# A change to a kernel

A Trainium2 kernel in Tile. Each change is traced through the code before it is run; then its result is given, and at the end why.

## The inputs

From the reference program:

~~~python
kernel_name = 'mk_adj_preln_d4_adj_128_52b722'
~~~

The reference program's inputs, by name, type and shape:

~~~text
x: float32 [3327, 128]
adj: float32 [3327, 3327]
L0_gnn_Wq: float32 [1024, 128]
L0_gnn_Wk: float32 [1024, 128]
L0_gnn_Wv: float32 [1024, 128]
L0_gnn_Wo: float32 [128, 1024]
L1_gnn_embed: float32 [128, 128]
L1_gnn_layer: float32 [256, 128]
L1_gnn_embed_bias: float32 [128]
L1_gnn_layer_bias: float32 [128]
L2_gnn_weight: float32 [128, 128]
L2_gnn_bias: float32 [128]
L3_gnn_W_in: float32 [128, 128]
L3_gnn_W_out: float32 [128, 128]
~~~

## The kernel

This version passes the check below. Parts that the changes do not touch are left out, as marked.

~~~python
from collections import deque
from contextlib import ExitStack
import concourse.bass as bass
import concourse.tile as tile
from concourse import mybir
from concourse._compat import with_exitstack
from concourse.bass import ds
from concourse.masks import make_identity
F32 = mybir.dt.float32
F32R = mybir.dt.float32r
I32 = mybir.dt.int32
AF = mybir.ActivationFunctionType
ALU = mybir.AluOpType
AX = mybir.AxisListType
PSUM = bass.MemoryType.PSUM
DRAM = bass.MemoryType.DRAM
P = 128
N = 3327
D = 128
H = 8
HD = D * H
NT = 26
NP = NT * P
NQ = NT // 2
KW = NP // 4
# ... lines 26 to 31 left out
NG = HEADS // 4
# ... lines 33 to 41 left out
LN_EPS = 1e-5
L1_EPS = 1e-7
L1_MAX_TANH = 1.0 - 1e-6
L2_MIN_NORM = 1e-15
# ... lines 46 to 51 left out
def pieces(m):
    return [(0, 112), (112, m)] if m == P - 1 else [(0, m)]
# ... lines 54 to 58 left out
def gnn_kernel(ctx: ExitStack, tc: tile.TileContext, x, adj, Wq, Wk, Wv, Wo, embed, layer,
# ... lines 60 to 62 left out
    const = ctx.enter_context(tc.tile_pool(name="const", bufs=1))
    ident = const.tile([P, P], F32, name="ident")
# ... lines 65 to 77 left out
    def load_x(pool):
        xs = pool.tile([P, NT, D], F32, name="xs")
        nc.vector.memset(xs[96:P, NT - 1, :], 0.0)
        for p0, p1 in pieces(P - 1):
# ... lines 82 to 86 left out
    def evac(o, i, scale=None):
# ... lines 88 to 101 left out
    class Small:
        def __init__(self, pool, pre):
            self.pool, self.pre, self.n = pool, pre, 0
        def new(self):
            self.n += 1
            return self.pool.tile([P, NT], F32, name=f"{self.pre}{self.n}")
        def tt(self, a, b, op):
            o = self.new()
            nc.vector.tensor_tensor(o, a, b, op=op)
            return o
        def mul(self, a, b):
            return self.tt(a, b, ALU.mult)
        def add(self, a, b):
            return self.tt(a, b, ALU.add)
        def ts(self, a, s1, op0, s2=None, op1=None):
            o = self.new()
            if op1 is None:
                nc.vector.tensor_scalar(o, a, s1, None, op0=op0)
            else:
                nc.vector.tensor_scalar(o, a, s1, s2, op0=op0, op1=op1)
            return o
        def recip(self, a):
            o = self.new()
            nc.vector.reciprocal(o, a)
            return o
        def div(self, a, b):
            return self.mul(a, self.recip(b))
        def act(self, a, f, scale=1.0):
            o = self.new()
            nc.scalar.activation(o, a, f, scale=scale)
            return o
        def fused(self, a, s, op0, b, op1):
            o = self.new()
            nc.vector.scalar_tensor_tensor(o, a, s, b, op0=op0, op1=op1)
            return o
        def sqrt(self, a):
            v = self.ts(a, 1e-30, ALU.max)
            s = self.act(v, AF.Sqrt, 0.25)
            return self.fused(self.div(v, s), 0.25, ALU.mult, s, ALU.add)
        def artanh(self, a, top):
            v = self.ts(a, top, ALU.min)
            v2 = self.mul(v, v)
            r = self.fused(v, 1.0, ALU.add, self.recip(self.ts(v, -1.0, ALU.mult, 1.0, ALU.add)), ALU.mult)
            g = self.act(r, AF.Ln)
            s = self.ts(v2, 1.0 / 13.0, ALU.mult)
            for k in (11.0, 9.0, 7.0, 5.0, 3.0):
                s = self.fused(s, 1.0 / k, ALU.add, v2, ALU.mult)
            s = self.fused(s, 1.0, ALU.add, v, ALU.mult)
            small = self.ts(v, 0.25, ALU.is_lt)
            d = self.fused(g, -0.5, ALU.mult, s, ALU.add)
            return self.fused(g, 0.5, ALU.mult, self.mul(small, d), ALU.add)
    def sumsq(sm, a, tmp):
        nc.scalar.activation(tmp, a, AF.Square)
        o = sm.new()
        nc.vector.tensor_reduce(o, tmp, axis=AX.X, op=ALU.add)
        return o
    def normed(sm, xs, h, tmp):
        s = sm.new()
        nc.vector.tensor_reduce(s, xs, axis=AX.X, op=ALU.add)
        mean = sm.ts(s, 1.0 / D, ALU.mult)
        nc.vector.tensor_tensor(h, xs, over_d(mean), op=ALU.subtract)
        var = sm.ts(sumsq(sm, h, tmp), 1.0 / D, ALU.mult, LN_EPS, ALU.add)
        r = sm.recip(sm.sqrt(var))
        nc.vector.tensor_tensor(h, h, over_d(r), op=ALU.mult)
        nc.vector.tensor_scalar(h, h, 0.0, None, op0=ALU.max)
    def transposed(psum, src, dst):
        for c in range(7):
            ps = psum.tile([P, 4, P], F32, name="ps_t")
            ts = tiles_of(c)
            for t in ts:
                nc.tensor.transpose(ps[:, t - 4 * c, :], src[:, t, :], ident)
            evac(dst[:, ts[0] * P:(ts[-1] + 1) * P],
                 ps[:, :len(ts), :].rearrange("p a b -> p (a b)"))
    def weight_T(pool, psum, w, name, order=None, scale=None):
        k = w.shape[0] // P
        raw = pool.tile([P, k, P], F32, name="w_raw", bufs=2)
        nc.sync.dma_start(raw, w.rearrange("(k p) d -> p k d", p=P))
        wt = pool.tile([P, k * P], F32, name=name)
        for k0 in range(0, k, 4):
            m = min(4, k - k0)
            ps = psum.tile([P, 4, P], F32, name="ps_t")
            for i in range(m):
                nc.tensor.transpose(ps[:, i, :], raw[:, k0 + i, :], ident)
            full = ps[:, :m, :].rearrange("p a b -> p (a b)")
            if order == "by element":
                i0, n = k0 * P // H, m * P // H
                evac(wt.rearrange("f (e i) -> f i e", e=H)[:, i0:i0 + n, :],
                     full.rearrange("f (i e) -> f i e", e=H), scale)
            else:
                evac(wt[:, k0 * P:(k0 + m) * P], full, scale)
        return wt
    def places(tensor, t0, nt, n_el, offset=0):
        return bass.AP(tensor=tensor.tensor, offset=tensor.offset + offset + t0 * P,
                       ap=[[NT * P, P], [GP, n_el], [1, nt * P]])
    class Square:
# ... lines 197 to 200 left out
        def load(self, j):
            if j == 0:
                self.cols = self.pool.tile([P, NT, P], F32, name="cols")
            self.rows = self.pool.tile([P, KW], F32, name="rows")
            n0 = self.s * P + 32 * j
            m = min(32, N - n0)
            if m < 32:
                nc.gpsimd.memset(self.rows, 0.0)
            for i in range(4):
                w = KW - (i == 3)
                nc.sync.dma_start(self.rows[32 * i:32 * i + m, :w], adj[n0:n0 + m, i * KW:i * KW + w])
            nc.gpsimd.memset(self.rows[96:P, KW - 1:KW], NOTHING)
        def turn(self, j, half):
            t0 = half * NQ
            nc.vector.transpose(self.cols[:, t0:t0 + NQ, 32 * j:32 * j + 32],
                                self.rows.rearrange("p (x t) -> p t x", t=NT)[:, t0:t0 + NQ, :])
        def largest(self, j):
            nc.vector.tensor_reduce(self.rm[:, j:j + 1], self.rows, axis=AX.X, op=ALU.max)
# ... lines 219 to 224 left out
        def back(self):
            self.four = self.small.tile([P, 4], F32, name=f"four{self.s % 4}")
            nc.sync.dma_start(self.four, rowmax_d[:, self.s * P:(self.s + 1) * P].rearrange("i p -> p i"))
        def finish(self):
            b = self.small.tile([P, 1], F32, name=f"b{self.s % 4}")
            nc.vector.tensor_reduce(b, self.four, axis=AX.X, op=ALU.max)
            nc.vector.tensor_tensor(b, b, bmax[:, self.s:self.s + 1], op=ALU.add)
# ... lines 232 to 241 left out
    def head_rows(tensor):
        return bass.AP(tensor=tensor.tensor, offset=tensor.offset, ap=[[N, HEADS], [1, N]])
    with tc.tile_pool(name="a1", bufs=1) as a1, tc.tile_pool(name="a2", bufs=2) as a2, \
            tc.tile_pool(name="a4", bufs=4) as a4, tc.tile_pool(name="a_t", bufs=1) as a_t, \
            tc.tile_pool(name="a_ps", bufs=6, space=PSUM) as a_ps, \
            tc.tile_pool(name="c_ps", bufs=1, space=PSUM) as c_ps:
        xs = load_x(a1)
        w_t = {"q": weight_T(a1, a_ps, Wq, "wq", "by element", HALF_SCALE),
               "k": weight_T(a1, a_ps, Wk, "wk", "by element"), "v": weight_T(a1, a_ps, Wv, "wv")}
        h = a1.tile([P, NT, D], F32, name="h")
        tmp = a1.tile([P, NT, D], F32, name="tmp")
        hT = a1.tile([P, NP], F32, name="hT")
        normed(Small(a1, "s"), xs, h, tmp)
        transposed(a_ps, h, hT)
        ends = a1.tile([H + 1, P], F32, name="ends")
        nc.vector.memset(ends, 1.0)
        nc.vector.memset(ends[:H], 0.0)
        nc.gpsimd.dma_start(oT_d[:, GN:GN + P], ends)
        def projected(s, t, b):
            ps = a_ps.tile([P, 4 * P], F32, name="ps_t")
            nc.tensor.matmul(ps, hT[:, t * P:(t + 1) * P], w_t[s][:, b * 512:(b + 1) * 512], start=True, stop=True)
            return ps
        bounds = []
        for t0 in range(0, NT, 2):
            for s in "kq":
                st = {i: a2.tile([P, H, 2 * P], F32R if s == "q" else F32, name=f"st_{s}{i}")
                      for i in range(2 if s == "q" else 1)}
                n2 = a2.tile([P, 2, P], F32, name=f"n2{s}")
                for i in range(2):
                    t = t0 + i
                    sq = a4.tile([P, H, P], F32, name="sq")
                    for b in range(2):
                        ps = projected(s, t, b)
                        by_e = ps.rearrange("p (e i) -> p e i", e=4)
                        part = (slice(None), slice(4 * b, 4 * b + 4), slice(i * P, (i + 1) * P))
                        if s == "k":
                            nc.vector.tensor_copy(st[0][part], by_e)
                        else:
                            nc.scalar.copy(st[0][part], by_e)
                            nc.vector.tensor_tensor(st[1][part], by_e, st[0][part].bitcast(F32), op=ALU.subtract)
                        nc.scalar.activation(sq[:, 4 * b:4 * b + 4, :], by_e, AF.Square)
                    for m in (4, 2, 1):
                        nc.gpsimd.tensor_tensor(n2[:, i:i + 1, :] if m == 1 else sq[:, 0:m, :],
                                                sq[:, 0:m, :], sq[:, m:2 * m, :], op=ALU.add)
                if s == "k":
                    nc.sync.dma_start(places(kraw_d, t0, 2, H), st[0])
                for half in range(2) if s == "q" else ():
                    nc.sync.dma_start(places(qS_d, t0, 2, H, half * H * GP), st[half].bitcast(F32))
                nc.gpsimd.dma_start(bass.AP(tensor=n2_d[s].tensor, offset=n2_d[s].offset + t0 * P,
                                            ap=[[NT * P, P], [1, 2 * P]]), n2.rearrange("p t i -> p (t i)"))
            if t0 % 6 == 0 and len(bounds) < squares_of(0):
                bounds.append(square(a_t, len(bounds), a1))
                bounds[-1].gather()
        def bound_scores():
# ... lines 296 to 298 left out
            nc.vector.tensor_reduce(km2, kn[:, :N], axis=AX.X, op=ALU.max)
# ... lines 300 to 304 left out
            for b in range(7):
                ts = tiles_of(b)
                ps = a_ps.tile([P, 4, P], F32, name="ps_t")
                for t in ts:
                    nc.tensor.transpose(ps[:, t - 4 * b, :], qn[:, t * P:(t + 1) * P], ident)
                nc.vector.tensor_reduce(b2[:, ts[0]:ts[-1] + 1], ps[:, :len(ts), :], axis=AX.X, op=ALU.max)
# ... lines 311 to 315 left out
            nc.vector.tensor_reduce(fm, bmax, axis=AX.X, op=ALU.max)
            ps = c_ps.tile([P, P], F32, name="ps_k")
            nc.tensor.transpose(ps[:1, :], fm, ident)
            fm1 = a1.tile([1, 1], F32, name="fm1")
            nc.vector.tensor_reduce(fm1, ps[:1, :], axis=AX.X, op=ALU.max)
# ... lines 321 to 323 left out
        def k_halves(e):
# ... lines 325 to 328 left out
            for r in range(2):
                hi = a2.tile([P, NQ, P], F32R, name="st_k0")
                lo = a2.tile([P, NQ, P], F32R, name="st_q1")
                nc.scalar.copy(hi, of[:, r])
                nc.vector.tensor_tensor(lo, of[:, r], hi.bitcast(F32), op=ALU.subtract)
# ... lines 334 to 337 left out
        for t0 in range(0, NT, 2):
            if t0 == 0:
                wide = bound_scores()
            if t0 >= 10:
                k_halves(t0 // 2 - 5)
            sv = a2.tile([P, 2, HD], F32, name="st_v")
            for i in range(2):
                for b in range(2):
                    evac(sv[:, i, b * 512:(b + 1) * 512], projected("v", t0 + i, b))
            nc.gpsimd.dma_start(v_rows[:, t0:t0 + 2], sv)
    oT_heads = oT_d[:, 0:GN].rearrange("e (d n) -> e d n", n=N)
    with tc.tile_pool(name="d1", bufs=1) as d1, tc.tile_pool(name="d2", bufs=2) as d2, \
            tc.tile_pool(name="d_ps", bufs=2, space=PSUM) as d_ps:
        loose = nc.values_load(wide[0:1, 0:1], min_val=0, max_val=1)
        def whole(src, w, name):
            o = d2.tile([H, 2, w], F32, name=name)
            nc.sync.dma_start(o, src.rearrange("i e n -> e i n"))
            nc.vector.tensor_tensor(o[:, 0], o[:, 0], o[:, 1], op=ALU.add)
# ... lines 356 to 361 left out
        with tc.If(loose > 0):
            for s in range(squares_of(0), NT):
                square(d2, s, d2)
            for t in range(NT):
# ... lines 366 to 370 left out
                with tc.For_i(0, HEADS, 1) as d:
# ... lines 372 to 374 left out
                    for r in range(2):
                        for b in range(4):
# ... lines 377 to 382 left out
                            nc.vector.tensor_tensor(sc[:m, :nq], ps[:m, :nq],
                                                    ar_q[:m, r, 4 * b:4 * b + nq, :], op=ALU.add)
                            nc.vector.tensor_reduce(mx[:m, 4 * r + b:4 * r + b + 1], sc[:m, :nq], axis=AX.XY,
                                                    op=ALU.max)
                    m1 = d2.tile([P, 1], F32, name="m1")
                    nc.vector.tensor_reduce(m1[:m], mx[:m], axis=AX.X, op=ALU.max)
                    nc.sync.dma_start(
                        shift_d[ds(d, 1), t * P:t * P + m].rearrange("a n -> (a n)").unsqueeze(1), m1[:m])
            for c in range(NC):
# ... lines 392 to 396 left out
                with tc.For_i(0, HEADS, 1) as d:
# ... lines 398 to 401 left out
                    vh = d2.tile([P, NT, H], F32, name="vh")
                    nc.sync.dma_start(vh.rearrange("p t e -> p (t e)"), bass.AP(
                        tensor=v_d.tensor, offset=v_d.offset,
                        ap=[[N * H, HEADS], [NT * H, P], [1, NT * H]])[ds(d, 1)].rearrange("a p x -> (a p) x"))
                    va = d2.tile([P, NT, H + 1], F32, name="va")
                    nc.vector.memset(va, 1.0)
                    nc.vector.tensor_copy(va[:, :, 0:H], vh)
                    po = d_ps.tile([P, CW], F32, name="po_x")
                    for t in range(NT):
# ... lines 411 to 414 left out
                        nc.vector.tensor_tensor(ex[:m, :w], s[:m, :w], ac[:m, t, :w], op=ALU.add)
                        nc.vector.tensor_tensor(ex[:m, :w], ex[:m, :w], mb[:m, :w], op=ALU.subtract)
                        nc.scalar.activation(ex[:m, :w], ex[:m, :w], AF.Exp, scale=2.0)
                        nc.tensor.matmul(po[:H + 1, :w], va[:m, t, :], ex[:m, :w],
                                         start=(t == 0), stop=(t == NT - 1))
                    oh = d2.tile([H + 1, CW], F32, name="oh")
                    nc.vector.tensor_copy(oh[:, :w], po[:H + 1, :w])
                    nc.sync.dma_start(oT_heads[:, ds(d, 1), c0:c0 + w].rearrange("e a n -> e (a n)"), oh[:, :w])
    with tc.tile_pool(name="e1", bufs=1) as e1, tc.tile_pool(name="e_adj", bufs=30) as e_adj, \
            tc.tile_pool(name="e2", bufs=2) as e2, tc.tile_pool(name="e_e", bufs=1) as e_e, \
            tc.tile_pool(name="e_t", bufs=1) as e_t, tc.tile_pool(name="e_h", bufs=1) as e_h, \
            tc.tile_pool(name="e_ps", bufs=1, space=PSUM) as e_ps:
        KT = [e1.tile([P, 3, NQ * P], F32R, name=f"KT{i}") for i in range(2)]
        QS = [e1.tile([P, 4, CW], F32R, name=f"QS{i}") for i in range(2)]
        VA = [e1.tile([P, NT, 4, H + 1], F32, name=f"VA{i}") for i in range(2)]
# ... lines 430 to 432 left out
        def load_qk(c, g):
            b = (c * NG + g) % 2
            w, c0 = width_of(c), c * CW
            for j in range(4):
                d = 4 * g + j
                k0, nk = max(0, j - 1), 1 if j in (0, 3) else 2
                q_d = qS_d[:, :, d * N + c0:d * N + c0 + w].rearrange("i e n -> (i e) n")
                for r in range(2):
                    r0 = 64 * r + 32 * (1 - j % 2)
                    k_d = kS_d[:, :, d, r * NQ * P:(r + 1) * NQ * P].rearrange("i e n -> (i e) n")
                    for i in range(2):
                        nc.sync.dma_start(KT[b][r0 + 16 * i:r0 + 16 * i + 16, k0:k0 + nk, :].bitcast(F32),
# ... lines 445 to 449 left out
        def negate_q(c, g):
            b, w = (c * NG + g) % 2, width_of(c)
            for j in range(3):
                for r in range(2):
                    r0 = 64 * r + 32 * (1 - j % 2)
                    nc.gpsimd.tensor_scalar(QS[b][r0:r0 + 32, j + 1, :w], QS[b][r0:r0 + 32, j, :w].bitcast(F32),
                                            -1.0, 0.0, op0=ALU.mult, op1=ALU.add)
        def load_v(c, g):
            v = e2.tile([P, 4, NT * H], F32, name="VR", bufs=1)
            nc.sync.dma_start(v, bass.AP(tensor=v_d.tensor, offset=v_d.offset + 4 * g * N * H,
                                         ap=[[NT * H, P], [N * H, 4], [1, NT * H]]))
            return v
        def spread_v(c, g, v):
            nc.gpsimd.tensor_copy(VA[(c * NG + g) % 2][:, :, :, 0:H], v.rearrange("p j (t e) -> p t j e", e=H))
# ... lines 464 to 470 left out
        def load_shift(c):
            w = width_of(c)
            s = e2.tile([P, CW], F32, name="shb", bufs=2)
            nc.sync.dma_start(s[:, :w], bound_d[c * CW:c * CW + w].unsqueeze(0).to_broadcast([P, w]))
            return s
        with tc.If(loose < 1), tc.manual_schedule():
            for i in range(2):
                nc.gpsimd.memset(VA[i], 1.0)
            zero = e2.tile([P, CW], F32, name="OS", bufs=1)[:32]
# ... lines 480 to 487 left out
            by_vector = deque()
# ... lines 489 to 491 left out
            touched = deque(maxlen=48)
            last = {}
            after = mybir.DependencyInfo(mybir.DependencyClass.Sync, mybir.DependencyReason.DATA)
            def touch(u, rows, x):
                of = {banks(u)[r] for r in rows}
# ... lines 497 to 499 left out
                for i in of:
                    if i in last:
                        tc.add_manual_dep(x.ins, last[i].ins.name, after, reason="the same bank")
                    last[i] = x
                touched.append((x, of))
            def bank(u, r):
                return S[:, banks(u)[r], :width_of(pairs[u][0])]
            def seed(u, r):
                c, g, q = pairs[u]
                w = width_of(c)
                touch(u, [r], nc.vector.tensor_tensor(bank(u, r), adj_of[c][2 * q + r][:, :w], shift_of[c][:, :w],
                                                      op=ALU.subtract))
# ... lines 512 to 521 left out
            def exps(u, j):
                w, (even, odd) = width_of(pairs[u][0]), banks(u)
                e = e_of[u, j] = e_e.tile([P, 2, CW], F32, name=f"e{j}", bufs=(5, 4, 3, 2)[j])
                hand = j == 0 and by_hand(u)
                if even > odd and not hand:
                    touch(u, (0, 1), nc.scalar.activation(e[:, :, :w], S[:, odd:even + 1, :w], AF.Exp, scale=2.0))
                    return
                for r in range(1 if hand else 2):
                    touch(u, [r], nc.scalar.activation(e[:, 1 - r, :w], bank(u, r), AF.Exp, scale=2.0))
            def by_hand(u):
                return 0 <= u < n and pairs[u][2] in (0, 4, 8)
            def hand_exp(u):
# ... lines 534 to 538 left out
                nc.vector.tensor_scalar(whole, f, ROUNDER, ROUNDER, op0=ALU.add, op1=ALU.subtract)
                yield
                nc.vector.tensor_tensor(f, f, whole, op=ALU.subtract)
                yield
                nc.vector.tensor_scalar(power, whole, EXP_BITS, 2.0 ** 23, op0=ALU.add, op1=ALU.mult)
                for k in (4, 3, 2, 1):
                    yield
                    nc.vector.scalar_tensor_tensor(e, f if k == 4 else e, EXP_C[k], f, op0=ALU.add, op1=ALU.mult)
                yield
                nc.vector.scalar_tensor_tensor(e, e, EXP_C[0], power.bitcast(F32), op0=ALU.add, op1=ALU.mult)
            def heads_of(u, r):
                first = (u, r)
                if by_hand(u) and r == 1:
                    first = (u + 1, 0)
                elif by_hand(u - 1):
                    first = (u, 1) if r == 0 else (u - 1, 1)
                return [first] + [(u, r)] * 3
            def values(u, r):
                c, g, q = pairs[u]
                w, k = width_of(c), c * NG + g
                for j, (v, of) in enumerate(heads_of(u, r)):
                    nc.tensor.matmul(po[32 * j:32 * j + H + 1, :w], VA[k % 2][:, 2 * pairs[v][2] + of, j, :],
                                     e_of[v, j][:, 1 - of, :w], start=(q == 0 and r == 0),
                                     stop=(q == NQ - 1 and r == 1))
            def store(u):
                c, g, q = pairs[u]
                w = width_of(c)
                o = e2.tile([P, CW], F32, name="OS", bufs=1)
                nc.vector.tensor_copy(o[:, :w], po[:, :w])
                w = min(w, N - c * CW)
                for j in range(4):
                    d = 4 * g + j
                    nc.gpsimd.dma_start(oT_d[:, d * N + c * CW:d * N + c * CW + w], o[32 * j:32 * j + H + 1, :w])
            def loads(u):
# ... lines 573 to 585 left out
                if g == NG - 1 and c + 1 < NC:
# ... lines 587 to 589 left out
                    while len(adj_of[c + 1]) < min(NT, 2 * q + 6):
                        adj_of[c + 1].append(load_adj(c + 1, len(adj_of[c + 1])))
            behind = {}
            def plan(u, f, *a):
                behind.setdefault(u, []).append((f, a))
            def plan_squares(c):
                for k, s in enumerate(range(squares_of(c), squares_of(c + 1))):
                    sq, u = Square(e_t, s), (c * NG + 7 * k + 1) * NQ
                    for j in range(4):
                        plan(u, sq.load, j)
                        plan(u + 7, sq.turn, j, 0)
                        plan(u + 11, sq.turn, j, 1)
                        plan(u + 12, sq.largest, j)
                        u += NQ
                    for k, f in ((0, sq.gather), (1, sq.back), (7, sq.finish), (8, sq.store)):
# ... lines 605 to 615 left out
            for i in range(-4, 4 * n + 15):
# ... lines 617 to 622 left out
                if at == 0 and by_hand(i // 4):
                    by_vector.append(hand_exp(i // 4))
                if at == 0 and by_vector:
                    for k in range(2 if by_hand(i // 4) else 3):
                        if by_vector and next(by_vector[0], True):
                            by_vector.popleft()
# ... lines 629 to 642 left out
                            scores(u, j)
                    u, r = ((i - 11) // 4, 0) if at == 3 else ((i - 13) // 4, 1)
                    if 0 <= u < n:
                        values(u, r)
                if at == 0 and 0 <= i // 4 < n:
                    loads(i // 4)
    BLOCKS = (range(0, 16), range(16, NT))
    wts = ctx.enter_context(tc.tile_pool(name="wts", bufs=1))
    big = ctx.enter_context(tc.tile_pool(name="big", bufs=1))
    strips = ctx.enter_context(tc.tile_pool(name="strips", bufs=6))
    part = ctx.enter_context(tc.tile_pool(name="part", bufs=3))
    banks_u = ctx.enter_context(tc.tile_pool(name="banks_u", bufs=1, space=PSUM))
    ctx.enter_context(tc.manual_schedule())
    def bank_u(i):
        return banks_u.tile([P, 4 * P], F32, name=f"pu{i}")
    scratch = deque()
    def next_bank():
        scratch.rotate(-1)
        return bank_u(scratch[-1])
    def arr(name, w=D):
        return big.tile([P, NT, w], F32, name=name)
    xs, ys, hT, uT = arr("xs"), (arr("y0"), arr("y1")), big.tile([P, NP], F32, name="hT"), big.tile([P, NP], F32, name="uT")
# ... lines 665 to 676 stand in the diff
            nc.sync.dma_start(node_rows(out, t0, m), xs[:, t0:m, :])
        if t1 == NT:
            for p0, p1 in pieces(P - 1):
                nc.gpsimd.dma_start(out[(NT - 1) * P + p0:(NT - 1) * P + p1], xs[p0:p1, NT - 1, :])
    spent = [0.0]
    def spend(us):
        spent[0] += us
    def cost():
        v, spent[0] = spent[0], 0.0
        return v
    class Part(Small):
        def __init__(self, pre, own):
            self.pre, self.own, self.n = pre, own, 0
        def new(self):
            self.n += 1
            spend(0.22)
            return wts.tile([P, len(self.own)], F32, name=f"{self.pre}_{self.n}")
        def act(self, v, f, scale=1.0):
            spend(1.5)
            return super().act(v, f, scale)
        def at(self, v, t):
            i = t - self.own[0]
            return v[:, i:i + 1]
    chains = deque()
    def start(g):
        chains.append([g, 0.0])
        return chains[-1]
    def tick(us):
        while chains and us > 0:
            c = chains[0]
            if c[1] > us:
                c[1] -= us
                return
            us -= c[1]
            try:
                c[1] = next(c[0])
            except StopIteration:
                chains.popleft()
    def drain(until=None):
        while chains and (until is None or until in chains):
            for _ in chains.popleft()[0]:
                pass
    def fours(ts):
# ... lines 720 to 736 stand in the diff
        for t in ts:
            st = part.tile([P, 6], F32, name="st", bufs=8)
            nc.vector.bn_stats(st, xs[:, t, :])
            nc.vector.bn_aggr(mv[:, t - ts[0], :], st)
            yield 0.5
        r = sm.recip(sm.sqrt(sm.ts(mv[:, :, 1], LN_EPS, ALU.add)))
        off = sm.mul(sm.ts(mv[:, :, 0], -1.0, ALU.mult), r)
        yield cost()
# ... lines 745 to 763 stand in the diff
        for t0 in range(sm.own[0], sm.own[-1] + 1, step):
            ts = range(t0, min(t0 + step, sm.own[-1] + 1))
            ps = next_bank()
            for t in ts:
                nc.tensor.matmul(ps[:, (t - t0) * k:(t - t0 + 1) * k], lhsT[:, t * P:(t + 1) * P], w,
# ... lines 769 to 778 stand in the diff
            nc.scalar.activation(y[:, t, :], a[:, t, 0:D], AF.Copy, scale=sm.at(al, t))
            add_scaled(y[:, t, :], b, sm.at(be, t), y[:, t, :])
            yield 0.4
    def width(c):
        return min(4 * P, N - c * 4 * P)
    def chunks_of(ts):
        return range(ts[0] // 4, -(-(ts[-1] + 1) // 4))
    def copied(v, got):
        for c, ps in got.items():
            w = width(c)
            nc.scalar.copy(v[:, c * 4 * P:c * 4 * P + w], ps[:, :w])
            yield 0.5
    def received(sm, got):
# ... lines 792 to 798 stand in the diff
                nc.tensor.matmul(ps[:, t - sm.own[0]:t - sm.own[0] + 1], sq[:, (t - ts[0]) * P:(t - ts[0] + 1) * P],
                                 ones, start=True, stop=True)
        sm.last = sm.new()
        nc.vector.tensor_copy(sm.last, ps[:, :len(sm.own)])
        yield 0.5
    strip_list = deque()
    strip_held = deque()
    def feed(k):
        while strip_list and len(strip_held) < k:
            rows, t, c0, w = strip_list.popleft()
            s = strips.tile([P, 4 * 4 * P], F32, name="strip")
            for p0, p1 in pieces(rows_of(t)):
                (nc.sync if t % 2 else nc.gpsimd).dma_start(s[p0:p1, :w], rows[t * P + p0:t * P + p1, c0:c0 + w])
            strip_held.append(s)
    def cols_of(ts):
        c0 = ts[0] * P
        return c0, min(N, (ts[-1] + 1) * P) - c0
    def aggregate(y, ts, first_bank, ready=None, deg=None, deg_w=None):
        c0, w = cols_of(ts)
        cs = chunks_of(ts)
        got = {c: bank_u(first_bank + c - cs[0]) for c in cs}
        for t in range(NT):
            if ready is not None and t == second[0]:
                drain(ready)
            feed(6)
            m = rows_of(t)
            s = strip_held.popleft()
            for c in cs:
# ... lines 827 to 829 left out
                tick(k * 0.00172)
            if deg is not None:
                nc.vector.tensor_reduce(deg[:m, t:t + 1], s[:m, :deg_w or w], axis=AX.X, op=ALU.add)
        return got
    def ball_sum(sm, coef, aa, ab, y2, least):
        xy = sm.mul(coef, ab)
        x2 = sm.mul(sm.mul(coef, coef), aa)
        e = sm.ts(xy, 2.0, ALU.mult, 1.0, ALU.add)
        rd = sm.recip(sm.ts(sm.fused(x2, y2[:, 0:1], ALU.mult, e, ALU.add), least, ALU.max))
        na = sm.fused(e, y2[:, 0:1], ALU.add, coef, ALU.mult)
        return sm.mul(na, rd), sm.mul(sm.ts(x2, -1.0, ALU.mult, 1.0, ALU.add), rd)
    def sum_norm(sm, al, be, aa, ab, y2):
        b2 = sm.fused(be, y2[:, 0:1], ALU.mult, be, ALU.mult)
        cross = sm.mul(sm.fused(al, 2.0, ALU.mult, be, ALU.mult), ab)
        return sm.sqrt(sm.add(sm.mul(sm.mul(al, aa), al), sm.add(b2, cross)))
    def clip_of(sm, n):
        return sm.ts(sm.recip(n), L2_MAXNORM, ALU.mult, 1.0, ALU.min)
    def over_degree(sm, g):
        pos = sm.ts(g, 0.0, ALU.is_gt)
        return sm.recip(sm.add(sm.mul(g, pos), sm.ts(pos, -1.0, ALU.mult, 1.0, ALU.add)))
    def on_all(v, name):
        o = wts.tile([P, D], F32, name=name)
        nc.gpsimd.dma_start(o, v.unsqueeze(0).to_broadcast([P, D]))
        return o
    def with_product(w, b):
        tmp = wts.tile([P, D], F32, name="w_tmp")
        nc.vector.tensor_tensor(tmp, w[:, 0:D], b, op=ALU.mult)
        nc.vector.tensor_reduce(w[:, D:D + 1], tmp, axis=AX.X, op=ALU.add)
        return w
    def row_sum(name, v):
        o, tmp = wts.tile([P, 1], F32, name=name), wts.tile([P, D], F32, name="w_tmp")
        nc.vector.tensor_tensor(tmp, v, v, op=ALU.mult)
        nc.vector.tensor_reduce(o, tmp, axis=AX.X, op=ALU.add)
        return o
# ... lines 864 to 898 stand in the diff
    emb_w = wts.tile([P, D + 1], F32, name="emb_w")
    nc.gpsimd.dma_start(emb_w[:, 0:D], embed)
    lay_w = [wts.tile([P, D + 1], F32, name=f"lay_w{i}") for i in range(2)]
    for i in range(2):
        nc.gpsimd.dma_start(lay_w[i][:, 0:D], layer[i * P:(i + 1) * P])
    w_in, w_out = wts.tile([P, D], F32, name="w_in"), wts.tile([P, D], F32, name="w_out")
    nc.gpsimd.dma_start(w_in, W_in)
    nc.gpsimd.dma_start(w_out, W_out)
    w2T = wts.tile([P, D + 1], F32, name="w2T")
    ones = wts.tile([P, 1], F32, name="ones")
    nc.vector.memset(ones, 1.0)
    deg = [wts.tile([P, NT], F32, name=f"deg{i}") for i in range(4)]
    for g in deg:
        nc.vector.memset(g, 1.0)
    def prepare():
        bs = [row_sum("eb2", eb), row_sum("lb2", lb)]
        with_product(emb_w, eb)
        for i in range(2):
            with_product(lay_w[i], lb)
        yield 3.0
        hb2 = row_sum("hb2", hb)
        sm = Part("b", range(1))
        bn = sm.ts(sm.sqrt(hb2), L2_MIN_NORM, ALU.max)
        bt = sm.act(bn, AF.Tanh)
        bc = sm.mul(sm.div(bt, bn), clip_of(sm, sm.ts(bt, L2_MIN_NORM, ALU.max)))
        nc.vector.tensor_scalar(hb, hb, bc[:, 0:1], None, op0=ALU.mult)
        hb2 = row_sum("hb3", hb)
        yield cost()
        ps = next_bank()
        nc.tensor.transpose(ps[:, :P], w_raw, ident)
        nc.vector.tensor_copy(w2T[:, 0:D], ps[:, :P])
        with_product(w2T, hb)
        yield 1.5
        sums.extend(bs + [hb2])
    sums = []
    scratch.extend((6, 7))
    for k0 in (0, 4):
        ps = next_bank()
# ... lines 937 to 974 stand in the diff
        cu = sm.div(sm.act(nu, AF.Tanh), nu)
        ww = sm.new()
# ... lines 977 to 1021 stand in the diff
        sm = Part(f"t{b}", BLOCKS[b])
        yield from received(sm, got)
        un = sm.ts(sm.sqrt(sm.last), L2_MIN_NORM, ALU.max)
        rr = sm.new()
        for ts in fours(sm.own):
            ps = next_bank()
            for t in ts:
# ... lines 1029 to 1036 stand in the diff
        k2 = sm.mul(sm.mul(sm.div(sm.artanh(n2, L2_MAX_TANH), n2), p2), sm.div(t1, un))
        rn = sm.ts(sm.mul(k2, sm.sqrt(rr)), L2_MIN_NORM, ALU.max)
        t3 = sm.act(rn, AF.Tanh)
        k3 = sm.mul(sm.mul(sm.div(t3, rn), k2), clip_of(sm, sm.ts(t3, L2_MIN_NORM, ALU.max)))
        yield cost()
        for t in sm.own:
            add_scaled(xs[:, t, :], a[:, t, 0:D], sm.at(k3, t), xs[:, t, :])
            yield 0.25
    def pre3(b):
        yield from layer_norm(Part(f"v{b}", BLOCKS[b]), ys[0])
    def finish(ts, v, w, r, last):
        for four in fours(ts):
            ps = next_bank()
            for t in four:
                nc.tensor.matmul(ps[:, (t - four[0]) * P:(t - four[0] + 1) * P], v[:, t * P:(t + 1) * P], w,
                                 start=True, stop=True)
            for t in four:
                add_scaled(xs[:, t, :], ps[:, (t - four[0]) * P:(t - four[0] + 1) * P], r[:, t:t + 1], xs[:, t, :])
            if last:
                store_nodes(four[0], four[-1] + 1)
            yield 1.2
    def inverse_degree(i, j):
        sm = Part(f"w{i}", range(NT))
        return over_degree(sm, sm.add(deg[i], deg[j]))
    def use(*banks):
        scratch.clear()
        scratch.extend(banks)
    first, second = BLOCKS
    final = (range(12, NT), range(0, 8), range(8, 12))
    for of, rows in ((BLOCKS, adjT), (BLOCKS, adjT), (BLOCKS, adj), (final, adjT)):
        for ts in of:
            c0, w = cols_of(ts)
            strip_list.extend((rows, t, c0, w) for t in range(NT))
# ... lines 1070 to 1091 stand in the diff
    def both(f, g, b, got):
# ... lines 1093 to 1101 stand in the diff
    start(both(post1, pre2, 0, got))
    got = aggregate(ys[0], second, 4)
    drain()
    use(7, 4, 5, 6)
    ready = start(both(post1, pre2, 1, got))
    got = aggregate(ys[1], first, 0, ready=ready)
    use(7, 0, 1, 2, 3)
    start(both(post2, pre3, 0, got))
    got = aggregate(ys[1], second, 4)
    drain()
    use(7, 4, 5, 6)
    ready = start(both(post2, pre3, 1, got))
    got = aggregate(ys[0], first, 0, ready=ready, deg=deg[1])
    use(7, 0, 1, 2, 3)
    start(copied(hT, got))
    got = aggregate(ys[0], second, 4, deg=deg[2])
    start(copied(hT, got))
    got = aggregate(ys[0], final[0], 0, deg=deg[3])
    drain()
    use(7, 0, 1, 2, 3)
    start(copied(uT, got))
    r_in, r_out = inverse_degree(1, 2), inverse_degree(0, 3)
    start(finish(range(NT), hT, w_out, r_out, False))
    start(finish(final[0], uT, w_in, r_in, True))
    got = aggregate(ys[0], final[1], 4)
    drain()
# ... lines 1128 to 1131 left out
    drain()
    start(copied(uT, got))
    start(finish(final[2], uT, w_in, r_in, True))
    drain()
# ... lines 1136 to 1138 left out
_OUTS = [((N, D), "float32")]
def kernel(**inputs):
# ... lines 1141 to 1143 left out
    from concourse import mybir as _mybir
    from concourse.bass_utils import run_bass_kernel_spmd as _run
    nc = _bacc.Bacc("TRN2", target_bir_lowering=False, num_devices=1)
    arrays, args = {}, []
    for name in _INS:
        a = _np.ascontiguousarray(inputs[name])
        arrays[f"in_{name}_dram"] = a
        args.append(nc.dram_tensor(f"in_{name}_dram", a.shape, _mybir.dt.from_np(a.dtype),
                                   kind="ExternalInput").ap())
    for i, (shape, dtype) in enumerate(_OUTS):
        dt = _mybir.dt.from_np(_np.dtype(dtype))
        args.append(nc.dram_tensor(f"out_{i}_dram", shape, dt, kind="ExternalOutput").ap())
# ... lines 1156 to 1159 left out
~~~

## The check

Each version is built for the chip and then run in the instruction-level simulator with its race detector on. The run must end, and the outputs must be finite and agree with the reference within bounds. A version can fail by a data race, a semaphore race, a deadlock, NaN or inf, wrong values, a read of memory that it has not written, or a refusal by the build. The simulator fills memory that was never written with NaN and refuses most reads of bytes that still belong to an earlier tile. Tile gives a tile its slot at its first write; tiles of one tag take their slots in the order in which the code first writes them, while other ready work may be reordered; a deadlock over slots is found when the kernel is built. The race detector takes semaphore waits and drains, with what follows from them, as order. Queue order serves between TensorE's matmuls and transposes, except in the row-tile case below; on another engine it does not order a compute instruction's write after an earlier compute instruction's read, whatever the distance. It also counts as data races, when nothing orders them, two engines on one PSUM bank and 32-partition quadrant, reads included; two matmuls from different row tiles of one tiling mode into one bank and quadrant; and two Pool instructions in which different Q7 cores both read or both write the same 16 partitions, the cores being counted from each operand's start partition. A wait on an engine's compute instruction covers its earlier compute instructions. Most reads of SBUF or PSUM bytes last written under another tensor's name are refused, padding included.

## Change 1, to the kernel above

~~~diff
--- before.py
+++ after.py
@@ -665,12 +665,13 @@
     a, w1 = arr("a", D + 1), arr("w", D + 1)
     def node_rows(d, t0, t1):
         return d[t0 * P:t1 * P].rearrange("(t p) d -> p t d", p=P)
-    def load_nodes():
-        nc.gpsimd.memset(xs[96:P, NT - 1, :], 0.0)
-        nc.sync.dma_start(xs[:, 0:13, :], node_rows(x, 0, 13))
-        nc.sync.dma_start(xs[:, 13:NT - 1, :], node_rows(x, 13, NT - 1))
-        for p0, p1 in pieces(P - 1):
-            nc.sync.dma_start(xs[p0:p1, NT - 1, :], x[(NT - 1) * P + p0:(NT - 1) * P + p1])
+    def load_nodes(t0, t1):
+        m = min(t1, NT - 1)
+        nc.sync.dma_start(xs[:, t0:m, :], node_rows(x, t0, m))
+        if t1 == NT:
+            nc.gpsimd.memset(xs[96:P, NT - 1, :], 0.0)
+            for p0, p1 in pieces(P - 1):
+                nc.sync.dma_start(xs[p0:p1, NT - 1, :], x[(NT - 1) * P + p0:(NT - 1) * P + p1])
     def store_nodes(t0, t1):
         m = min(t1, NT - 1)
         if t0 < m:
@@ -720,17 +721,25 @@
         return [range(t, min(t + 4, ts[-1] + 1)) for t in range(ts[0], ts[-1] + 1, 4)]
     def columns(ts):
         return slice(ts[0] * P, (ts[-1] + 1) * P)
+    def nodes2(v, ts):
+        return v[:, ts[0]:ts[-1] + 1]
     def nodes(v, ts):
         return v[:, ts[0]:ts[-1] + 1, :]
     def flat(ps, ts, k=P):
         return ps[:, :len(ts) * k]
     def add_scaled(dst, v, s, b):
         nc.vector.scalar_tensor_tensor(dst, v, s, b, op0=ALU.mult, op1=ALU.add)
-    def row_squares(sm, dst, ts, rows):
-        sq = part.tile([P, 4, P], F32, name="sq")
+    late = deque()
+    def reduce_late(k=0):
+        while len(late) > k:
+            late.popleft()()
+    def square_of(ts, rows, sm, dst):
+        sq = part.tile([P, 4, P], F32, name="sq", bufs=6)
         nc.scalar.activation(sq[:, :len(ts), :], rows, AF.Square)
         t0 = sm.own[0]
-        nc.vector.tensor_reduce(dst[:, ts[0] - t0:ts[-1] + 1 - t0], sq[:, :len(ts), :], axis=AX.X, op=ALU.add)
+        late.append(lambda: nc.vector.tensor_reduce(dst[:, ts[0] - t0:ts[-1] + 1 - t0], sq[:, :len(ts), :],
+                                                    axis=AX.X, op=ALU.add))
+        reduce_late(1)
     def layer_norm(sm, h):
         ts = sm.own
         mv = wts.tile([P, len(ts), 2], F32, name=f"{sm.pre}_mv")
@@ -745,19 +754,27 @@
         for t in ts:
             nc.scalar.activation(h[:, t, :], xs[:, t, :], AF.Relu, scale=sm.at(r, t), bias=sm.at(off, t))
             yield 0.28
-    def turned(h):
-        def go(ts):
+    def centred(sm, h, add=None):
+        ts = sm.own
+        mv = wts.tile([P, len(ts), 2], F32, name=f"{sm.pre}_mv")
+        sm.hh = sm.new()
+        for four in fours(ts):
+            for t in four:
+                if add:
+                    add(t)
+                st = part.tile([P, 6], F32, name="st", bufs=8)
+                nc.vector.bn_stats(st, xs[:, t, :])
+                nc.vector.bn_aggr(mv[:, t - ts[0], :], st)
+                nc.vector.tensor_scalar(h[:, t, :], xs[:, t, :], mv[:, t - ts[0], 0:1], 0.0, op0=ALU.subtract, op1=ALU.max)
+                yield 1.4 if add else 0.7
             ps = next_bank()
-            for t in ts:
-                nc.tensor.transpose(ps[:, (t - ts[0]) * P:(t - ts[0] + 1) * P], h[:, t, :], ident)
-            nc.vector.tensor_copy(hT[:, columns(ts)], flat(ps, ts))
-        return go
-    def squared(sm, h):
-        o = sm.new()
-        for ts in fours(sm.own):
-            row_squares(sm, o, ts, nodes(h, ts))
-            yield 0.8
-        sm.last = o
+            for t in four:
+                nc.tensor.transpose(ps[:, (t - four[0]) * P:(t - four[0] + 1) * P], h[:, t, :], ident)
+            nc.scalar.copy(hT[:, columns(four)], flat(ps, four))
+            square_of(four, nodes(h, four), sm, sm.hh)
+        sm.r = sm.recip(sm.sqrt(sm.ts(mv[:, :, 1], LN_EPS, ALU.add)))
+        sm.r2 = sm.mul(sm.r, sm.r)
+        sm.hh = sm.mul(sm.hh, sm.r2)
     def project(sm, lhsT, w, take):
         k = w.shape[-1]
         step = 4 * P // k
@@ -769,10 +786,11 @@
                                  start=True, stop=True)
             take(ts, flat(ps, ts, k).rearrange("p (t o) -> p t o", o=k))
             yield 1.0
+        reduce_late()
     def take_a(sm, aa):
         def take(ts, ps):
             nc.scalar.copy(nodes(a, ts), ps)
-            row_squares(sm, aa, ts, ps[:, :, 0:D])
+            square_of(ts, ps[:, :, 0:D], sm, aa)
         return take
     def spread(sm, y, al, be, b):
         for t in sm.own:
@@ -792,7 +810,7 @@
         yield from copied(uT, got)
         ps = next_bank()
         for ts in fours(sm.own):
-            sq = part.tile([P, 4 * P], F32, name="sq")
+            sq = part.tile([P, 4, P], F32, name="sq", bufs=6).rearrange("p a b -> p (a b)")
             nc.scalar.activation(flat(sq, ts), uT[:, columns(ts)], AF.Square)
             yield 1.2
             for t in ts:
@@ -864,35 +882,39 @@
     f_ot = [uT[:, i * 9 * P:(i + 1) * 9 * P].rearrange("p (e i) -> p e i", e=H + 1) for i in range(2)]
     f_ot += [w1.rearrange("p t o -> p (t o)")[:, i * 9 * P:(i + 1) * 9 * P].rearrange(
         "p (e i) -> p e i", e=H + 1) for i in range(2)]
+    f_ot += [strips.tile([P, 16 * P], F32, name="strip")[:, 0:9 * P].rearrange("p (e i) -> p e i", e=H + 1)
+             for i in range(4)]
     woT = uT[:, 18 * P:26 * P].rearrange("p (e o) -> p e o", e=H)
     f_oT = [ys[1].rearrange("p t o -> p (t o)")[:, i * 8 * P:(i + 1) * 8 * P].rearrange(
         "p (e i) -> p e i", e=H) for i in range(3)]
     f_rc = [ys[1].rearrange("p t o -> p (t o)")[:, (24 + i) * P:(25 + i) * P] for i in range(2)]
     wo = hT[:, 0:HD]
     def f_load(t):
-        (nc.gpsimd if t % 2 else nc.sync).dma_start(f_ot[t % 4], bass.AP(
+        (nc.gpsimd if t % 2 else nc.sync).dma_start(f_ot[t % 8], bass.AP(
             tensor=oT_d.tensor, offset=oT_d.offset + t * P * P, ap=[[P, P], [GP, H + 1], [1, P]]))
     def f_norm(t):
-        ot, rc = f_ot[t % 4], f_rc[t % 2]
+        ot, rc = f_ot[t % 8], f_rc[t % 2]
         nc.vector.reciprocal(rc, ot[:, H, :])
         nc.vector.tensor_tensor(ot[:, 0:H, :], ot[:, 0:H, :], rc.unsqueeze(1).to_broadcast([P, H, P]), op=ALU.mult)
     def f_turn(t):
         for k0 in (0, 4):
             ps = bank_u(2 * (t % 2) + k0 // 4)
             for e in range(4):
-                nc.tensor.transpose(ps[:, e * P:(e + 1) * P], f_ot[t % 4][:, k0 + e, :], ident)
+                nc.tensor.transpose(ps[:, e * P:(e + 1) * P], f_ot[t % 8][:, k0 + e, :], ident)
             nc.scalar.copy(f_oT[t % 3][:, k0:k0 + 4, :].rearrange("p e i -> p (e i)"), ps)
     def f_mul(t):
         py = bank_u(4 + t % 2)
         for e in range(H):
             nc.tensor.matmul(py[:, :D], f_oT[t % 3][:, e, :], woT[:, e, :], start=(e == 0), stop=(e == H - 1))
         nc.vector.tensor_tensor(xs[:, t, :], xs[:, t, :], py[:, :D], op=ALU.add)
+    f_load(0)
+    f_load(1)
     nc.sync.dma_start(wo, Wo)
-    for t in range(2):
+    f_load(2)
+    load_nodes(0, 4)
+    for t in range(3, 7):
         f_load(t)
-    load_nodes()
-    for t in range(2, 4):
-        f_load(t)
+    load_nodes(4, NT)
     eb, lb, hb = on_all(embed_bias, "eb"), on_all(layer_bias, "lb"), on_all(bias, "hb")
     w_raw = wts.tile([P, D], F32, name="w_raw")
     nc.gpsimd.dma_start(w_raw, weight)
@@ -937,38 +959,37 @@
         for i in range(4):
             nc.tensor.transpose(ps[:, i * P:(i + 1) * P], wo.rearrange("o (i e) -> o e i", e=H)[:, k0 + i, :], ident)
         nc.scalar.copy(woT[:, k0:k0 + 4, :].rearrange("p e o -> p (e o)"), ps)
-    state = {}
-    def pre1(b):
-        sm = state["p", b] = Part(f"p{b}", BLOCKS[b])
+    hh_all, r_all = (wts.tile([P, NT], F32, name=n) for n in ("hh_all", "r_all"))
+    def pre1(ts):
+        sm = Part(f"p{ts[0]}", ts)
         h = ys[0]
-        yield from layer_norm(sm, h)
-        yield from squared(sm, h)
-        sm.hh = sm.last
+        yield from centred(sm, h)
+        reduce_late()
         nx = sm.ts(sm.sqrt(sm.hh), L1_EPS, ALU.max)
         s1 = sm.div(sm.artanh(nx, L1_MAX_TANH), nx)
-        for ts in fours(sm.own):
-            turned(h)(ts)
-            yield 1.0
+        nc.vector.tensor_copy(hh_all[:, ts[0]:ts[-1] + 1], sm.hh)
+        nc.vector.tensor_copy(r_all[:, ts[0]:ts[-1] + 1], sm.r)
         yield cost() * 0.3
         aa = sm.new()
         yield from project(sm, hT, emb_w, take_a(sm, aa))
+        aa, ab = sm.mul(aa, sm.r2), sm.mul(nodes(a, ts)[:, :, D], sm.r)
         an = sm.sqrt(aa)
         nv = sm.ts(sm.mul(s1, an), L1_EPS, ALU.max)
         c1 = sm.div(sm.mul(sm.act(nv, AF.Tanh), s1), nv)
-        ab = nodes(a, sm.own)[:, :, D]
         eb2 = sums[0]
         al, be = ball_sum(sm, c1, aa, ab, eb2, L1_EPS)
         yn = sm.ts(sum_norm(sm, al, be, aa, ab, eb2), L1_EPS, ALU.max)
         f = sm.div(sm.artanh(yn, L1_MAX_TANH), yn)
-        al, be = sm.mul(al, f), sm.mul(be, f)
+        al, be = sm.mul(sm.mul(al, sm.r), f), sm.mul(be, f)
         yield cost() * 0.5
         yield from spread(sm, ys[0], al, be, eb)
-    def keep1(b):
-        def take(ts, ps):
-            nc.scalar.copy(nodes(w1, ts), ps)
-        yield from project(state["p", b], hT, lay_w[0], take)
+    def keep1(ts):
+        def take(own, ps):
+            for t in own:
+                nc.scalar.activation(w1[:, t, :], ps[:, t - own[0], :], AF.Copy, scale=r_all[:, t:t + 1])
+        yield from project(Part("k", ts), hT, lay_w[0], take)
     def post1(b, got):
-        sm, was = Part(f"q{b}", BLOCKS[b]), state["p", b]
+        sm = Part(f"q{b}", BLOCKS[b])
         yield from received(sm, got)
         uu = sm.sqrt(sm.last)
         nu = sm.ts(uu, L1_EPS, ALU.max)
@@ -977,45 +998,43 @@
         def take(ts, ps):
             for t in ts:
                 add_scaled(w1[:, t, :], ps[:, t - ts[0], :], sm.at(cu, t), w1[:, t, :])
-            row_squares(sm, ww, ts, nodes(w1, ts)[:, :, 0:D])
+            square_of(ts, nodes(w1, ts)[:, :, 0:D], sm, ww)
         yield cost() * 0.6
         yield from project(sm, uT, lay_w[1], take)
         gn = sm.mul(cu, uu)
-        nz = sm.ts(sm.sqrt(sm.add(was.hh, sm.mul(gn, gn))), L1_EPS, ALU.max)
+        nz = sm.ts(sm.sqrt(sm.add(nodes2(hh_all, sm.own), sm.mul(gn, gn))), L1_EPS, ALU.max)
         sz = sm.div(sm.artanh(nz, L1_MAX_TANH), nz)
         wn = sm.sqrt(ww)
         nv2 = sm.ts(sm.mul(sz, wn), L1_EPS, ALU.max)
         c2 = sm.div(sm.mul(sm.act(nv2, AF.Tanh), sz), nv2)
         al, be = ball_sum(sm, c2, ww, nodes(w1, sm.own)[:, :, D], sums[1], L1_EPS)
         yield cost()
-        for t in sm.own:
+        def add(t):
             add_scaled(xs[:, t, :], w1[:, t, 0:D], sm.at(al, t), xs[:, t, :])
             add_scaled(xs[:, t, :], lb, sm.at(be, t), xs[:, t, :])
-            yield 0.4
+        added[b] = add
+    added = {}
     def pre2(b):
         sm = Part(f"r{b}", BLOCKS[b])
         h = ys[1]
-        yield from layer_norm(sm, h)
-        yield from squared(sm, h)
-        xn = sm.ts(sm.sqrt(sm.last), L2_MIN_NORM, ALU.max)
+        yield from centred(sm, h, added[b])
+        reduce_late()
+        xn = sm.ts(sm.sqrt(sm.hh), L2_MIN_NORM, ALU.max)
         ax = sm.div(sm.artanh(xn, L2_MAX_TANH), xn)
-        for ts in fours(sm.own):
-            turned(h)(ts)
-            yield 1.0
         yield cost() * 0.3
         aa = sm.new()
         yield from project(sm, hT, w2T, take_a(sm, aa))
+        aa, ab = sm.mul(aa, sm.r2), sm.mul(nodes(a, sm.own)[:, :, D], sm.r)
         an = sm.ts(sm.sqrt(aa), L2_MIN_NORM, ALU.max)
         th = sm.act(sm.mul(an, ax), AF.Tanh)
         c1 = sm.mul(sm.div(th, an), clip_of(sm, sm.ts(th, L2_MIN_NORM, ALU.max)))
-        ab = nodes(a, sm.own)[:, :, D]
         hb2 = sums[2]
         al, be = ball_sum(sm, c1, aa, ab, hb2, L2_MIN_NORM)
         yn = sm.ts(sum_norm(sm, al, be, aa, ab, hb2), L2_MIN_NORM, ALU.max)
         pf = clip_of(sm, yn)
         pn = sm.ts(sm.mul(yn, pf), L2_MIN_NORM, ALU.max)
         f = sm.mul(sm.div(sm.artanh(pn, L2_MAX_TANH), pn), pf)
-        al, be = sm.mul(al, f), sm.mul(be, f)
+        al, be = sm.mul(sm.mul(al, sm.r), f), sm.mul(be, f)
         yield cost() * 0.5
         yield from spread(sm, ys[1], al, be, hb)
     def post2(b, got):
@@ -1029,8 +1048,9 @@
                 nc.tensor.transpose(ps[:, (t - ts[0]) * P:(t - ts[0] + 1) * P], uT[:, t * P:(t + 1) * P], ident)
             u = nodes(a, ts)[:, :, 0:D]
             nc.scalar.activation(u, flat(ps, ts).rearrange("p (t o) -> p t o", o=D), AF.Relu)
-            row_squares(sm, rr, ts, u)
+            square_of(ts, u, sm, rr)
             yield 1.0
+        reduce_late()
         t1 = sm.ts(sm.act(un, AF.Tanh), L2_MIN_NORM, ALU.max)
         p2 = clip_of(sm, t1)
         n2 = sm.ts(sm.mul(t1, p2), L2_MIN_NORM, ALU.max)
@@ -1070,22 +1090,24 @@
     f_norm(0)
     f_norm(1)
     f_turn(0)
+    f_load(7)
     for t in range(NT):
         if t + 2 < NT:
             f_norm(t + 2)
         if t + 1 < NT:
             f_turn(t + 1)
-        if t + 4 < NT:
-            f_load(t + 4)
+        if t + 8 < NT:
+            f_load(t + 8)
         f_mul(t)
-        if t == 5:
+        if t == 4:
             start(prepare())
-        if t == first[-1]:
-            drain()
-            start(pre1(0))
-        tick(1.1)
-        if t >= NT - 4:
-            feed(t - NT + 5)
+        if t == 7:
+            start(pre1(range(0, 8)))
+        if t == 15:
+            start(pre1(range(8, 16)))
+        tick(3.5)
+        if t >= NT - 3:
+            feed(t - NT + 4)
     nc.gpsimd.memset(uT[:, N:NP], 0.0)
     use(*range(8))
     drain()
@@ -1093,9 +1115,9 @@
         yield from f(b, got)
         yield from g(b)
     use(7, 4, 5, 6)
-    ready = start(pre1(1))
-    start(keep1(0))
-    start(keep1(1))
+    ready = start(pre1(second))
+    start(keep1(first))
+    start(keep1(second))
     got = aggregate(ys[0], first, 0, ready=ready, deg=deg[0], deg_w=final[0][0] * P)
     drain()
     use(7, 0, 1, 2, 3)
~~~

### Trace

1. The hunks, in order.
- `load_nodes(t0, t1)`: `xs` loads in two ranges; the Pool memset of `xs[96:P, 25]` moves into the second.
- `nodes2`, `late`, `reduce_late`, `square_of`: the reduce of `sq` is deferred by one call; tag `sq` gets `bufs=6`.
- `centred` replaces `turned` and `squared`: `h = max(x - mean, 0)` on VectorE, ScalarE evacuation to `hT`, `sm.r`, `sm.r2`.
- `project` ends with `reduce_late()`; `take_a`, `received`, `post1`, `post2` follow the new `sq`.
- `f_ot` grows to 8 buffers, four of them tiles of tag `strip` (pool `strips`, `bufs=6`); indices become `t % 8`; the first loads are reordered.
- `pre1(ts)`, `keep1(ts)`, `hh_all`, `r_all`, `added`: `r` is folded into later scalars.
- Main loop: `f_load(t + 8)`, chains start at t = 4, 7, 15, `tick(3.5)`, `feed` from t = 23.

2. `f_ot` reuse. Loads 0 to 6 come first, `f_load(7)` after `f_turn(0)`, and trip t loads t + 8 up to t = 17. Buffer t % 8 was last read by `f_turn(t)`, traced in trip t − 1, so the reload follows its reader in trace order. `f_norm(t + 2)` reads a load traced six trips earlier. Each view is 9·128 = 1152 of 2048 columns, and only loaded columns are read.

3. `strip` slots. Loads 4 to 7 take 4 of 6 slots. `f_ot[4]` serves t = 4, 12, 20; `[5]` 5, 13, 21; `[6]` 6, 14, 22; `[7]` 7, 15, 23. Last readers: `f_turn(20)` in trip 19, up to `f_turn(23)` in trip 22. `feed(1)`, `feed(2)`, `feed(3)` come in trips 23 to 25, and `feed(6)` in `aggregate`. Could a strip wait on a slot whose reader stands behind it? Every reader of the four tiles is traced before the first `feed`. No cycle forms.

4. Space. `sq` is 512 × 4 = 2048 bytes a slot; three more slots add 6144 bytes. `Part` tiles of at most 64 bytes of data change in number: `pre1` now has three name prefixes (`p0`, `p8`, `p16`) in place of two. The large tiles sum to about 143 KiB: five of 13,312 bytes (`xs`, two `ys`, `hT`, `uT`), two of 13,416, strips 49,152. The per-tile padding of several hundred small tiles cannot be fixed from the printed lines, so no total is formed; the growth is small.

5. `load_nodes`. (0, 4) gives m = 4; (4, 26) gives m = 25, then the memset of partitions 96 to 127 and the pieces (0, 112), (112, 127). The memset is traced before the overlapping DMA, and partition 127 stays 0. Tiles 0 to 25 are all covered before `f_mul(0)`.

6. Is `xs[:, t]` final when `centred` reads it? `start(pre1(range(0, 8)))` follows `f_mul(7)` in trip 7, `range(8, 16)` follows `f_mul(15)`, and `second` starts after the loop. Each chain reads only finished tiles.

7. Is `sums` filled? `prepare` starts in trip 4 and chains run first in, first out, so `sums.extend` executes before `pre1` begins. `hT[:, 0:512]` overwrites `wo`, whose transposes are traced before the loop. PSUM: the chains use scratch banks 6, 7; `f_turn` uses 0 to 3, `f_mul` 4, 5.

8. The deferred reduce in `centred`, for `range(0, 8)`. `sm.hh = sm.new()` makes tile A. The first four queues a lambda with `dst` = A, columns 0:4; `reduce_late(1)` leaves it queued. The second four queues columns 4:8 and issues the first. The loop ends with one lambda still in `late`. No `yield` follows inside `centred`: it runs `sm.r = ...`, `sm.r2 = ...`, then `sm.hh = sm.mul(sm.hh, sm.r2)`, which reads all 8 columns of A and writes a new tile B.

9. Is the flush before that read? `centred` holds no `reduce_late()` call. The flush stands in the caller: `yield from centred(sm, h)` and then `reduce_late()`. So the VectorE multiply reading A[:, 0:8] is traced before the reduce writing A[:, 4:8]. Tile derives order from trace history, so it treats the late reduce as a write after that read and holds it behind the multiply. A is named `p0_1`, a fresh tag in `wts`, with one slot; only columns 0:4 have been written under that name. Columns 4:8 hold either bytes of a tile of the earlier, closed pools or unwritten memory. The earlier pools used much of SBUF, so a refusal as another tile's data is the likelier form; if the read returned NaN instead, B would carry it into `hh_all`. Rebinding `sm.hh` to B means the late write to A is never used. The same occurs on columns 4:8 of `p8`, columns 8:10 of `p16`, and the last four of both `pre2` blocks. This fault is certain on every schedule.

10. The other users of `late`. `project` flushes after its last `yield`, before `sm.mul(aa, sm.r2)` and `sm.sqrt(ww)`; `post2` flushes before using `rr`. With k = 129, step = 3, so `len(ts)` ≤ 3 fits `sq`. At most two `sq` tiles are pending against six slots.

11. Operands. `mv[:, i, 0:1]` is an fp32 SBUF pointer scalar written by `bn_aggr` just before on VectorE; the Trainium skill, "VectorE: DVE Perf Modes", warns that such a scalar is read stale without a semaphore, and Tile emits the wait for this traced read after write. The Copy in `keep1` takes `scale=r_all[:, t:t + 1]`, the form `spread` already uses with an SBUF source; ScalarE may read PSUM. `r_all` columns 16:26 are copied in `pre1(second)`, ahead of both `keep1` chains. `added[b]` is set at the end of `post1`, before `pre2` runs in `both`.

12. Arithmetic. relu(r·(x − mean)) = r·relu(x − mean) since r > 0; `aa` takes r², `ab` and `al` take r, and `w1` is scaled over all 129 columns. The algebra is consistent, apart from the missing columns of step 9.

13. Weighing. Slots, banks and load order close in steps 2 to 7. A refusal at build for space is possible but unsupported by a sum. The first certain fault is the read of `p0_1[:, 4:8]` by `sm.hh = sm.mul(sm.hh, sm.r2)` before its reduce, met in the first `pre1` chain, after the attention phase. The run should stop there as a read of memory not yet written under that name; NaN in the output is the second possibility.

Verdict before the run: it reads memory that it has not written, or goes out of bounds (chance of passing: 2 in 100).

### Result

The version read memory that it had not written, or went out of bounds.

~~~text
RuntimeError: Attempt to read data for sbuf tensor p0_1_104912 (id: 14804) accessed memory that's potentially conflicting with
  - KT0_5845 (line 427, id: 937)
~~~

## Trying a fix

Step 9 found this fault. The refused tensor `p0_1` is the `sm.hh` tile of `pre1(range(0, 8))`; its unwritten columns 4:8 still belong to `KT0_5845`, created at line 427. The last queued reduce must be issued inside `centred`, before the multiply, which serves all five blocks.

~~~diff
--- before.py
+++ after.py
@@ -775,4 +775,5 @@
         sm.r = sm.recip(sm.sqrt(sm.ts(mv[:, :, 1], LN_EPS, ALU.add)))
         sm.r2 = sm.mul(sm.r, sm.r)
+        reduce_late()
         sm.hh = sm.mul(sm.hh, sm.r2)
     def project(sm, lhsT, w, take):
~~~

Every column of the first `sm.hh` tile is now reduced before the multiply by `sm.r2` reads it, in `pre1` and `pre2` alike. The callers' own flushes find `late` empty and do nothing. No tile is added, and the build already got as far as the simulator, so space and slots stay as they were. What remains is a fault that the refused read hid, in the later chains or in the values; none shows in the printed lines. Chance of passing: 88 in 100.

The patched version passed the check.

The run confirms that the added `reduce_late()` makes the version pass; the patched version was not run on a chip. The patch cures the fault: the last group's columns are written before the multiply reads them. It keeps the deferral between groups and gives up no part of the change. The callers' `reduce_late()` calls after `centred` now find `late` empty; dropping them would be tidying only.

## Why change 1 failed

The code and the check decide the case: Tile takes dependencies in trace order, so a write traced later cannot supply an earlier read, and most reads of bytes last written under another tensor's name are refused, this multiply's included. Before the change `row_squares` issued each reduce at once, so `squared` had traced them all before it set `sm.last`.

A chip would be harmed: by the code, stale bytes times `sm.r2` would feed `nx`, `s1` and `hh_all` (not run).

The trace in hindsight. The forecast of the trace was right, and steps 8 and 9 decided it. One figure of step 4 is false: the large tiles it lists sum to 142,544 bytes, about 139 KiB, not 143 KiB; the verdict does not rest on it. In step 2, "of 2048 columns" holds only for the four views in `strip` tiles: `f_ot[0]` and `f_ot[1]` lie in `uT`, of 3328 columns, and `f_ot[2]` and `f_ot[3]` in `w1`, of 3354; the verdict does not rest on this either. In step 9, "the last four" of the second `pre2` block (10 tiles) is a group of only two columns, 8:10. The result settles the doubt of step 9: the read was refused over an earlier tile's bytes and did not return NaN. It settles the space doubt of step 4, since the build succeeded; that step's "three more slots" rests on the pool's `bufs=3`, as `row_squares` gave no override. The repeats that step 9 named for `p8`, `p16` and both `pre2` blocks are the same fault, removed by the same added line. The patched version passed, so no second fault was hidden from this check.

To carry over. When a change defers writes through a queue of closures, find the first traced read of each deferred destination and check that the flush is traced before it, including reads inside the helper that returns before its caller flushes.
